# A change to a kernel

A Trainium2 kernel in raw Bass. Each change is traced through the code before it is run; then its result is given, and at the end why.

## The inputs

From the reference program:

~~~python
kernel_name = 'mk_prb_d1_jaxref_r8_18a394'
~~~

The reference program's inputs, by name, type and shape:

~~~text
L0_attn_x: float32 [8, 512, 128]
L0_attn_c_attn_w: float32 [384, 128]
L0_attn_c_attn_b: float32 [384]
L0_attn_q2l_w: float32 [32, 8]
L0_attn_q2l_b: float32 [32]
L0_attn_kv2l_w: float32 [32, 8]
L0_attn_kv2l_b: float32 [32]
L0_attn_l2o_w: float32 [8, 32]
L0_attn_l2o_b: float32 [8]
L0_attn_wqk_w: float32 [32, 32]
L0_attn_wqk_b: float32 [32]
L0_attn_cproj_w: float32 [128, 128]
L0_attn_cproj_b: float32 [128]
L0_ffn_router_w: float32 [7, 128]
L0_ffn_routing_bias: float32 [7]
L0_ffn_sw1: float32 [352, 128]
L0_ffn_sw2: float32 [128, 352]
L0_ffn_sw3: float32 [352, 128]
L0_ffn_ew1: float32 [7, 352, 128]
L0_ffn_ew2: float32 [7, 128, 352]
L0_ffn_ew3: float32 [7, 352, 128]
~~~

## The kernel

This version passes the check below. Parts that the changes do not touch are left out, as marked.

~~~python
import numpy as np
import concourse.bass as bass
from concourse import mybir
from contextlib import ExitStack
F32 = mybir.dt.float32
F32R = mybir.dt.float32r
BF16 = mybir.dt.bfloat16
I32 = mybir.dt.int32
U32 = mybir.dt.uint32
ALU = mybir.AluOpType
ACT = mybir.ActivationFunctionType
AX = mybir.AxisListType
B, T, C = 8, 512, 128
H = 16
HD = C // H
L = 32
I = 352
E = 7
P = 128
N = B * T
NT = N // P
HG = P // L
G_PER_PAIR = H // HG
PAIRS = B // 2
PT = 2 * T
QT = T // P
STEPS = PAIRS * H
GROUPS = STEPS // HG
SLOTS = 5
SBANKS = 3
KROWS = 3 * L
SROWS = KROWS + 2
VW = HD + 1
# ... lines 34 to 36 left out
IC = [P, P, I - 2 * P]
TC = 512
TT = TC // P
CHUNKS = N // TC
CW = C + 2
YRING = 4
ETILES = NT + E - 1
ETABLE = ETILES + 2
MASKED = -3.0e38
SCALE = float(L) ** -0.5
FIRST, LAST = -3, STEPS + 4
# ... lines 48 to 50 left out
TENSOR_ORDER = ('SSTSTTTSSTSTSTST', 'SSSTTTSTSTTSSSTT')
# ... lines 52 to 60 left out
XW = ETABLE // XL
KH, KL, QH, QL = range(4)
# ... lines 63 to 65 left out
    at, out = 0, {}
# ... lines 67 to 74 left out
LATE, LATE_W = columns(cosr=T, sinr=T, mask=T, wqk=P, wqk_b=1, lat_b=4)
# ... lines 76 to 78 left out
        part = np.asarray(parts[name], np.float32)
        out[:, where] = part.reshape(P, -1)
    return out
def key_tile(b, slot):
    return slot if b == 0 else QT - 1 - slot
# ... lines 84 to 91 left out
    mask = np.zeros((P, T), np.float32)
# ... lines 93 to 101 left out
        "cosr": np.tile(cos, (HG, 1)).astype(np.float32),
        "sinr": np.tile(sin * sign, (HG, 1)).astype(np.float32),
# ... lines 104 to 109 left out
def build(nc, d, out):
    ctx = ExitStack()
    with ctx:
        def keep(name, shape, dt):
            return ctx.enter_context(nc.sbuf_tensor(name, shape, dt))
        def sem(name):
            return ctx.enter_context(nc.semaphore(name))
        def under(*parts):
            with ExitStack() as below:
                return [below.enter_context(nc.sbuf_tensor(*part)) for part in parts]
        bank = [ctx.enter_context(nc.psum_tensor(f"bank{i}", [P, 512], F32)) for i in range(8)]
        latent = nc.dram_tensor("latent", [2, 2, C, N], F32, kind="Internal").ap()
        sorted_x = nc.dram_tensor("sorted_x", [ETABLE * P, CW], F32, kind="Internal").ap()
        early = keep("early", [P, EARLY_W], F32)
        tile_expert = keep("tile_expert", [P, ETABLE], I32)
        const_row = keep("const_row", [P, C], F32)
        w13H, = under(("w13H", [C, E, 2 * I], F32R))
        dkq = keep("dkq", [P, 4, 2, PT], F32R)
        attn_stack = ExitStack()
        with attn_stack:
            def sb(name, shape, dt):
                return attn_stack.enter_context(nc.sbuf_tensor(name, shape, dt))
            late = sb("late", [P, LATE_W], F32)
            wout = sb("wout", [C, C], F32)
            wl2 = sb("wl2", [KROWS, 4, P], F32R)
            v_all = sb("v_all", [P, NT, VB, VW], F32)
            w13, w2 = under(("w13", [C, E, 2 * I], F32), ("w2", [P, E, 3, C], F32))
# ... lines 137 to 156 stand in the diff
        rstd = sb("rstd", [P, NT], F32)
        shift = sb("shift", [P, NT], F32)
        fold = sb("fold", [P, FOLD_W], F32)
        shared = sb("shared", [P, SHARED_W], F32)
        wl2_raw = sb("wl2_raw", [KROWS, 4, P], F32)
# ... lines 162 to 174 left out
        hT = sb("hT", [P, 2, 3, TC], F32)
# ... lines 176 to 187 left out
        before, cnt, nt_e, end_e, off_e = (sb(name, [P, E], F32) for name in ("before", "cnt", "nt_e", "end_e",
                                                                             "off_e"))
        tot = pr
        tk1, tk2, tq1, tq2 = (dkq[:, kind, 1, :].bitcast(F32) for kind in range(4))
# ... lines 192 to 203 left out
        cosr, sinr, wqk = late[:, LATE["cosr"]], late[:, LATE["sinr"]], late[:, LATE["wqk"]]
        wqk_b, lat_b = late[:, LATE["wqk_b"]], late[:, LATE["lat_b"]]
# ... lines 206 to 219 left out
        wl_high, wl_low = sem("wl_high"), sem("wl_low")
        xc_high, xc_low = sem("xc_high"), sem("xc_low")
        qk_ready, qk_high, qk_low = sem("qk_ready"), sem("qk_high"), sem("qk_low")
        latent_out, stk_set = sem("latent_out"), [sem(f"stk_set{G}") for G in range(3)]
        fb_ready, fb_used = sem("fb_ready"), sem("fb_used")
        k0_added, k0_high, k0_low = sem("k0_added"), sem("k0_high"), sem("k0_low")
        q0_added, q0_ready, q0_high, q0_full, q0_low = (sem("q0_added"), sem("q0_ready"), sem("q0_high"),
                                                        sem("q0_full"), sem("q0_low"))
# ... lines 228 to 232 left out
        row_sorted = sem("row_sorted")
        VG = 3
# ... lines 235 to 242 stand in the diff
            @block.sync
# ... lines 244 to 250 stand in the diff
                sp.dma_start(wl2_raw[:], d["wl2"]).then_inc(wl2_in, 16)
                sp.dma_start(late[:], d["late"]).then_inc(late_in, 16)
                sp.wait_ge(pad_in, 16)
                for i in range(ETABLE // 4):
                    sp.dma_start(sorted_x[4 * P * i:4 * P * (i + 1), :].rearrange("(p a) c -> p a c", p=P),
                                 pad[:]).then_inc(pad_out, 16)
                def store_base(c):
# ... lines 258 to 278 stand in the diff
                            sp.dma_start(stk[L * r:L * (r + 1), 0, :, :].bitcast(F32),
                                         latent[hl, :, 2 * L:3 * L, 0:PT].rearrange("k i n -> i k n")
# ... lines 281 to 286 stand in the diff
                for G in range(3):
                    sp.wait_ge(stk_set[G], 48)
            @block.gpsimd
            def _(pool):
                nc.gpsimd.memset(v_all[:, :, :, HD], 1.0).then_inc(v_clear, 1)
                for s in range(CHUNKS):
# ... lines 293 to 301 left out
                def scatter(count):
                    for _ in range(count):
                        t = next(tiles)
                        pool.indirect_dma_start(sorted_x, bass.IndirectOffsetOnAxis(pos[:, t:t + 1], 0), xn[:, t, :],
                                                None).then_inc(row_sorted, 16)
                def add_halves(t1, t2, f, used, added):
                    half = slice(T * f, T * (f + 1))
                    pool.wait_ge(fb_used, used)
                    nc.gpsimd.tensor_tensor(t1[:, half], t1[:, half], t2[:, half], ALU.add).then_inc(added, 1)
                def low_half(kind, full, high, f, ready, low):
                    half = slice(T * f, T * (f + 1))
                    pool.wait_ge(ready, f + 1)
                    nc.gpsimd.tensor_tensor(dkq[:, kind, 0, half], full[:, half], dkq[:, high, 0, half].bitcast(F32),
                                            ALU.subtract).then_inc(low, 1)
                tiles = iter(range(NT))
                pool.wait_ge(pos_ready, 1)
# ... lines 318 to 336 stand in the diff
            @block.scalar
            def _(act):
                act.dma_start(early[:], d["early"]).then_inc(early_in, 16)
                def root(s):
                    act.wait_ge(var_ready, s + 1)
                    cols = slice(TT * s, TT * (s + 1))
# ... lines 343 to 424 left out
            def _(pe):
# ... lines 426 to 451 left out
                def fold_bias():
                    pe.wait_ge(m1_copied, 1)
                    for g in range(G_PER_PAIR):
                        last = nc.tensor.matmul(FB[:, C:C + 1], oproj[:, g, :], kvb, start=(g == 0),
                                                stop=(g == G_PER_PAIR - 1), skip_group_check=True)
                    last.then_inc(o_ready, 1)
                def fold_out():
                    pe.wait_ge(o_spread, 2)
                    nc.tensor.matmul(FB[:, 2 * C:3 * C], m1T[:], cprojT, start=True, stop=True,
                                     skip_group_check=True).then_inc(wout_ready, 1)
                def fold_const():
                    pe.wait_ge(wout_copied, 1)
                    nc.tensor.matmul(FB[:, 3 * C:4 * C], o_rep[:], cprojT, start=True, stop=False,
# ... lines 465 to 471 stand in the diff
                    if s:
                        values(s - 1)
                    if s in FOLDS:
                        FOLDS[s]()
# ... lines 476 to 479 left out
                def latents(c):
                    for k in range(2):
                        if c:
                            pe.wait_ge(qk_low, 2 * (c - 1) + k + 1)
                        split_product(QB[k][:], wq1H[:, k, :], wq1L[:, k, :], xcH[:, c % 2, :], xcL[:, c % 2, :]
                                      ).then_inc(qk_ready, 1)
# ... lines 486 to 489 left out
                def shared_hidden(c, k):
                    u = 3 * c + k
                    if u >= 2:
                        pe.wait_ge(sh_gate, u - 1)
                    for half in range(2):
                        cols = slice(half * I + P * k, half * I + P * k + IC[k])
                        last = split_product(HB[2 * (u % 2) + half][0:IC[k], :], w13sH[:, cols], w13sL[:, cols],
                                             xcH[:, c % 2, :], xcL[:, c % 2, :])
                    last.then_inc(sh_ready, 1)
                def project(c, place):
                    if (c, place) not in PROJECT:
                        return
                    n = PROJECT[c, place]
                    k, f, ab = PIECES[n]
                    if n == 0:
                        pe.wait_ge(stk_set[0], 48)
                        pe.wait_ge(wl_low, 1)
                        pe.wait_ge(pos_ready, 1)
                    else:
# ... lines 509 to 514 stand in the diff
                    if f:
                        pe.wait_ge(q0_full, f)
# ... lines 517 to 527 stand in the diff
                def prefix():
# ... lines 529 to 533 left out
                                     start=True, stop=True, skip_group_check=True).then_inc(prefix_ready, 1)
# ... lines 535 to 543 stand in the diff
                    shared_hidden(c, 0)
# ... lines 545 to 559 stand in the diff
                def norm_stats(s):
                    i = s
                    dve.wait_ge(x_in[i], 16)
                    for t in range(TT * i, TT * (i + 1)):
                        last = nc.vector.bn_stats(stats[:, t, :], x[:, i, t % TT, :])
                    last.then_inc(stats_ready, 1)
                    dve.wait_ge(stats_ready, s + 1)
                    for t in range(TT * i, TT * (i + 1)):
                        last = nc.vector.bn_aggr(mv[:, t, :], stats[:, t, :])
                    last.then_inc(mean_ready, 1)
# ... lines 570 to 579 left out
                def fold_heads():
                    dve.wait_ge(m1_ready, 1)
                    nc.vector.tensor_copy(m1T[:], FB[:, 0:C]).then_inc(m1_copied, 1)
                def fold_bias():
                    dve.wait_ge(o_ready, 1)
                    nc.vector.tensor_tensor(o_col[:], FB[:, C:C + 1], out_b, ALU.add).then_inc(o_spread, 1)
                    dve.wait_ge(o_spread, 1)
                    nc.vector.tensor_scalar(o_rep[:], ones, o_col[:, 0:1], None, ALU.mult).then_inc(o_spread, 1)
                def fold_out():
                    dve.wait_ge(wout_ready, 1)
                    nc.vector.tensor_copy(wout[:], FB[:, 2 * C:3 * C]).then_inc(wout_copied, 1)
                def fold_const():
# ... lines 592 to 598 stand in the diff
                for s in range(1, CHUNKS):
                    if s + 1 < CHUNKS:
                        norm_stats(s + 1)
                    inverse(s)
                    if s in FOLDS:
                        FOLDS[s]()
                dve.wait_ge(wq_high, 1)
# ... lines 606 to 614 stand in the diff
                    ins.then_inc(routed, 1)
                    dve.wait_ge(routed, chained[0])
                def clip_logits():
                    dve.wait_ge(v_copied, len(VGROUPS))
                    chain(nc.vector.tensor_tensor(lg[:], v_all[:, :, H, 0:E].rearrange("p t e -> p e t"),
                                                  router_b.unsqueeze(2).to_broadcast([P, E, NT]), ALU.add))
# ... lines 621 to 718 left out
                def shared_gate(c, k):
                    u = 3 * c + k
                    dve.wait_ge(sh_silu, u + 1)
                    if c >= 2:
                        dve.wait_ge(so_ready, c - 1)
                    nc.vector.tensor_tensor(hT[0:IC[k], c % 2, k, :], h1[0:IC[k], u % 2, :],
                                            HB[2 * (u % 2) + 1][0:IC[k], :], ALU.mult).then_inc(sh_gate, 1)
                def rope(c, place):
                    if (c, place) not in PROJECT:
                        return
                    n = PROJECT[c, place]
                    k, f, ab = PIECES[n]
                    half = slice(T * f, T * (f + 1))
                    if n == 0:
                        dve.wait_ge(late_in, 16)
                    dve.wait_ge(fb_ready, n + 1)
                    nc.vector.scalar_tensor_tensor(((tq1, tq2), (tk1, tk2))[k][ab][:, half], FB[:],
                                                   lat_b[:, 2 * k + ab:2 * k + ab + 1], (cosr, sinr)[ab],
                                                   ALU.add, ALU.mult).then_inc(fb_used, 1)
                def shared_add(c):
# ... lines 739 to 750 stand in the diff
                    latent_low(c)
# ... lines 752 to 759 stand in the diff
                    rope(c, 2)
# ... lines 761 to 773 stand in the diff
    yn = sb("yn", [P, 2, 2 * QT, C], F32)
    yT = sb("yT", [C, QT * P], F32)
    xres = sb("xres", [P, 2 * QT, C], F32)
    scratch = sb("scratch", [P, 2, T], BF16)
    mx = sb("mx", [P, 2, 2 * QT], F32)
# ... lines 779 to 791 left out
    cosr, sinr, mask = late[:, LATE["cosr"]], late[:, LATE["sinr"]], late[:, LATE["mask"]]
    wqk, wqk_b, lat_b = late[:, LATE["wqk"]], late[:, LATE["wqk_b"]], late[:, LATE["lat_b"]]
    S = bank[0:SBANKS]
# ... lines 795 to 808 stand in the diff
    st_ready, exp_done, cut_done, pv_done = sem("st_ready"), sem("exp_done"), sem("cut_done"), sem("pv_done")
# ... lines 810 to 821 left out
    XT, YE, GT = bank[4], bank[5], bank[6:8]
# ... lines 823 to 835 left out
        pair, part = (n - 20) // H, (n - 20) % H
# ... lines 837 to 845 left out
    with nc.Block() as block:
        @block.sync
        def _(sp):
            def fill(m):
                g, h, slot = m // HG, m % HG, m % SLOTS
                if h == 0 and g:
                    sp.wait_ge(kl_ready, 2 * g)
                    sp.wait_ge(qh_ready, 2 * g)
                    sp.wait_ge(ql_ready, 2 * g)
                if m >= SLOTS:
                    sp.wait_ge(st_ready, 8 * (m - SLOTS) + 8)
                rows = slice(L * h, L * (h + 1))
                for r, parts in enumerate((slice(KH, QH + 1, 2), slice(KH, QL + 1, 3), slice(KL, QH + 1))):
                    sp.dma_start(KQ[L * r:L * (r + 1), :, slot, :].bitcast(F32),
# ... lines 860 to 866 stand in the diff
                    sp.wait_ge(mxT_copied, m + 1)
                    for hl in range(2):
                        sp.dma_start(KQ[KROWS + hl:KROWS + hl + 1, 1, m % SLOTS, :].bitcast(F32),
                                     mxT[:, m % 2, hl, :].bitcast(F32)).then_inc(mx_in[m % 2], 16)
# ... lines 871 to 873 left out
            for half in range(2):
                sp.wait_ge(o_added, 2 * (PAIRS - 1) + half + 1)
# ... lines 876 to 879 left out
        def _(pool):
# ... lines 881 to 884 left out
            def add_q(G, f):
                half = slice(T * f, T * (f + 1))
                pool.wait_ge(pa_used, 8 * (G - 1) + 4 + 2 * f + 2)
                nc.gpsimd.tensor_tensor(tq1[:, half], tq1[:, half], tq2[:, half], ALU.add).then_inc(q_added, 1)
# ... lines 889 to 893 left out
            def low_q(G, f):
                half = slice(T * f, T * (f + 1))
                pool.wait_ge(qf_ready, 2 * (G - 1) + f + 1)
                nc.gpsimd.tensor_tensor(dkq[:, QL, G % 2, half], tq2[:, half], dkq[:, QH, G % 2, half].bitcast(F32),
                                        ALU.subtract).then_inc(ql_ready, 1)
            WORK = {(0, 0): (add_q, 1, 1),
# ... lines 900 to 904 left out
                    (3, -1): (add_q, 0, 0),
# ... lines 906 to 918 stand in the diff
                for slot in range(QT):
                    if 0 <= n < STEPS:
                        pool.wait_ge(exp_done, 8 * n + 2 * slot + 2)
                        step = min(PW[slot], PCOLS - PW[slot])
                        diag = prob[:, n % 4, slot, 0:2 * step].rearrange("p (b k) -> p b k", b=2)[:, :, 0:P]
# ... lines 924 to 938 left out
        def _(act):
            def high_k(G, f):
                half = slice(T * f, T * (f + 1))
                act.wait_ge(k_added, 2 * (G - 1) + f + 1)
                if G >= 2 and f == 0:
                    for m in range(HG * (G - 2), HG * (G - 1)):
                        act.wait_ge(filled[m % SLOTS], 48 * (m // SLOTS + 1))
                nc.scalar.copy(dkq[:, KH, G % 2, half], tk1[:, half]).then_inc(kh_ready, 1)
            def load_latents(G, r):
                pair, g = G // G_PER_PAIR, G % G_PER_PAIR
                if r == 0:
                    act.wait_ge(pa_ready, 8 * (G - 2))
                act.dma_start(stk[L * r:L * (r + 1), G % 2, :, :].bitcast(F32),
                             latent[(0, 0, 1)[r], :, L * g:L * (g + 1), PT * pair:PT * (pair + 1)
                                    ].rearrange("k i n -> i k n")).then_inc(stk_in[G % 2], 16)
# ... lines 954 to 959 left out
            def high_q(G, f):
                half = slice(T * f, T * (f + 1))
                act.wait_ge(wq_ready, 2 * (G - 1) + f + 1)
                nc.scalar.activation(dkq[:, QH, G % 2, half], M[:], ACT.Identity, bias=wqk_b).then_inc(qh_ready, 1)
            def full_q(G, f):
                half = slice(T * f, T * (f + 1))
                nc.scalar.activation(tq2[:, half], M[:], ACT.Identity, bias=wqk_b).then_inc(qf_ready, 1)
# ... lines 967 to 982 left out
            def load_w13(es):
                if es.start == 0:
                    act.wait_ge(pa_ready, 8 * GROUPS - 8)
                    act.wait_ge(kl_ready, 2 * GROUPS - 2)
                    act.wait_ge(wq_ready, 2 * GROUPS - 2)
# ... lines 988 to 1003 stand in the diff
                    load_latents(G + 1, part)
                if n in ROWS_AT:
                    load_rows(ROWS_AT[n])
                if n in W13_AT:
                    load_w13(slice(*W13_AT[n]))
# ... lines 1009 to 1071 left out
        def _(pe):
# ... lines 1073 to 1078 left out
            def value_round(pair, j, first, final):
# ... lines 1080 to 1087 left out
                for b in range(2):
                    cell, at = prob_at(b, j)
                    for hp in range(2):
                        q = 2 * b + hp
                        last = nc.tensor.matmul(Y[L * q:L * q + VW, c0:T],
# ... lines 1093 to 1095 left out
                if final:
                    last.then_inc(pv_done, 1)
            def project(G, part, ab):
                f = part % 2
                kd = 2 - 2 * (part // 2) + ab
# ... lines 1101 to 1111 stand in the diff
                nc.tensor.matmul(out_, wH, aL, start=False, stop=False)
                return nc.tensor.matmul(out_, wL, aH, start=False, stop=True)
            def x_transpose(t):
                if t % XW == 0:
                    pe.wait_ge(xs_in[t // XW], 16)
                if t == 0:
                    pe.wait_ge(exp_done, 8 * STEPS)
# ... lines 1119 to 1158 left out
            def scores(m, i):
                b = i % 2
                q = QT - 1 - key_tile(b, i // 2)
                w = max(P * (q + 1), 2 * P)
                k = 8 * m + i
                if i == 0:
                    pe.wait_ge(filled[m % SLOTS], 48 * (m // SLOTS + 1))
                if k >= SBANKS:
                    pe.wait_ge(s_max, k - SBANKS + 1)
                nc.tensor.matmul(S[k % SBANKS][:, 0:w], KQ[0:KROWS, 1, m % SLOTS, T * b + P * q:T * b + P * (q + 1)],
                                 KQ[0:KROWS, 0, m % SLOTS, T * b:T * b + w], start=True, stop=True).then_inc(s_ready, 1)
            def scores_by_key(n, i):
# ... lines 1171 to 1180 left out
                nc.tensor.matmul(ST[b][:, 0:T - q0], KQ[0:SROWS, 0, n % SLOTS, T * b + P * j:T * b + P * (j + 1)],
                                 KQ[0:SROWS, 1, n % SLOTS, T * b + q0:T * (b + 1)], start=True, stop=True
                                 ).then_inc(st_ready, 1)
            def latent_scores(G, f):
                pe.wait_ge(q_added, 2 * (G - 1) + f + 1)
# ... lines 1186 to 1194 stand in the diff
                if n == STEPS:
                    x_transpose(0)
                if n == STEPS + 2:
                    x_transpose(1)
                    hidden(0)
                kinds = TENSOR_ORDER[n % 2]
                for at in range(len(kinds) + 1):
                    m = n + 1
                    if at == MAX_T_AT[n % 2] and 0 <= m < STEPS:
                        pe.wait_ge(s_max, 8 * m + 8)
# ... lines 1205 to 1221 left out
                    if (n % 2, at) == SUMS_AT and pair is not None:
                        pe.wait_ge(y_copied, pair + 1)
                        m_free()
                        Z = M[:].rearrange("p (b q c) -> p q b c", b=2, q=QT)
# ... lines 1226 to 1230 left out
                    if at == OUT_AT[n % 2] and pair is not None:
                        m_free()
                        for t in range(QT):
                            last = nc.tensor.matmul(M[:, C * t:C * (t + 1)], yT[:, P * t:P * (t + 1)], wout[:],
                                                    start=True, stop=True, skip_group_check=True)
                        last.then_inc(out_ready, 1)
                        issued["o"] += 1
                    pair = values_of(n)
                    if (n % 2, at) in VALUES_AT and pair is not None:
                        for j, first, final in VALUES_AT[n % 2, at]:
# ... lines 1241 to 1247 stand in the diff
            x_transpose(2)
            pe.wait_ge(z_used, STEPS // 2)
            for half in range(2):
                for t in range(QT):
                    last = nc.tensor.transpose(bank[2 + half][:, P * t:P * (t + 1)],
                                               yn[:, (PAIRS - 1) % 2, QT * half + t, :], ident)
                last.then_inc(ynT_ready, 1)
            gate_transpose(0)
            for half in range(2):
                pe.wait_ge(ynT_copied, 2 * (PAIRS - 1) + half + 1)
                for t in range(QT):
                    last = nc.tensor.matmul((Y, M)[half][:, C * t:C * (t + 1)], (yT, ysb)[half][:, P * t:P * (t + 1)],
# ... lines 1260 to 1264 left out
            for t in range(2, ETILES + 2):
# ... lines 1266 to 1269 left out
                if t <= ETILES:
                    gate_transpose(t - 1)
# ... lines 1272 to 1279 stand in the diff
                t1, t2 = ((tk1, tk2), (tq1, tq2))[part // 2]
                kd = 2 - 2 * (part // 2) + ab
                if G > 1 and part // 2 == 0 and ab == 0:
                    dve.wait_ge(kl_ready, 2 * (G - 2) + f + 1)
                if G > 1 and part // 2 == 1 and ab == 0:
# ... lines 1285 to 1292 stand in the diff
                    dve.wait_ge(h_ready, t - 1)
                nc.vector.tensor_tensor(xsL[:, t % 2, :], XT[:, P * (t % 2):P * (t % 2 + 1)],
                                        xsH[:, t % 2, :].bitcast(F32), ALU.subtract).then_inc(xs_low, 1)
            def split_expert(e):
                if e == 0:
                    for m in range(STEPS - HG, STEPS):
                        dve.wait_ge(filled[m % SLOTS], 48 * (m // SLOTS + 1))
                dve.wait_ge(w13_in[W13_PART[e]], 16)
                nc.vector.tensor_copy(w13H[:, e, :], w13[:, e, :]).then_inc(w_high, 1)
                dve.wait_ge(w_high, e + 1)
# ... lines 1303 to 1311 stand in the diff
                    if (n, i) in SPLIT:
                        split_expert(SPLIT[n, i])
                    if n in (STEPS + 1, STEPS + 2) and i == 0:
                        low_xT(n - STEPS - 1)
                    m = n + 1
                    if i == MAX_LOW_AT[n % 2] and 0 <= m < STEPS:
                        dve.wait_ge(mxT_high, m + 1)
                        nc.vector.tensor_tensor(mxT[:, m % 2, 1, :], MXT, mxT[:, m % 2, 0, :].bitcast(F32),
                                                ALU.subtract).then_inc(mxT_copied, 1)
# ... lines 1321 to 1330 left out
                    if i == SUMS_USED_AT and pair is not None:
                        Z = M[:].rearrange("p (t h c) -> p t h c", t=2 * QT, h=2)
# ... lines 1333 to 1337 left out
                            dve.wait_ge(ynT_ready, 2 * (batches - 1))
# ... lines 1339 to 1359 stand in the diff
                    dve.wait_ge(silu_done, t + 1)
                    if t >= 2:
                        dve.wait_ge(gT_ready, t - 1)
                    nc.vector.tensor_tensor(gg[:, t % 2, :], g1[:, t % 2, :], bank[2 * (t % 2) + 1][:, 0:I], ALU.mult
                                            ).then_inc(gate_done, 1)
                if t % XW == 0:
                    last = min(t + XW, ETILES)
# ... lines 1367 to 1409 left out
    kinds = np.stack([block_diagonal(w.T, HG) for w in (q2l, q2l[swap], kv2l, kv2l[swap])], axis=1)
# ... lines 1411 to 1436 left out
        "wl2": np.tile(kinds, (3, 1, 1)),
# ... lines 1438 to 1449 left out
~~~

## The check

Each version is built for the chip and then run in the instruction-level simulator with its race detector on. The run must end, and the outputs must be finite and agree with the reference within bounds. A version can fail by a data race, a semaphore race, a deadlock, NaN or inf, wrong values, a read of memory that it has not written, or a refusal by the build. The simulator fills memory that was never written with NaN and refuses most reads of bytes that still belong to an earlier tile.

## Change 1, to the kernel above

~~~diff
--- before.py
+++ after.py
@@ -137,20 +137,25 @@
             w13L, = under(("w13L", [C, E, 2 * I], F32R))
             stk = sb("stk", [KROWS, 2, 2, PT], F32R)
             turns = [sb(name, [P, PT], F32) for name in ("tk1", "tk2", "tq1", "tq2")]
+            KQ_first, = under(("KQ_first", [P, 2, SLOTS, PT], F32R))
+            filled = [sem(f"filled{i}") for i in range(SLOTS)]
+            pa_ready, pa_used = sem("pa_ready"), sem("pa_used")
+            shared_state = (KQ_first, turns, filled, pa_ready, pa_used)
             base_out = [sem(f"base_out{i}") for i in range(OUT_SEMS)]
             prologue(nc, d, bank, sem, early, tile_expert, const_row, wout, wl2, v_all, late, stk, dkq, latent, sorted_x, out,
-                     base_out)
+                     base_out, shared_state)
             attention(nc, d, bank, sem, sb, early, late, wout, wl2, v_all, stk, turns, dkq, (w13, w13H, w13L, w2),
-                      latent, tile_expert, const_row, sorted_x, out, under, base_out)
+                      latent, tile_expert, const_row, sorted_x, out, under, base_out, shared_state)
 def prologue(nc, d, bank, sem, early, tile_expert, const_row, wout, wl2, v_all, late, stk, dkq, latent, sorted_x, out,
-             base_out):
+             base_out, shared_state):
+    KQ_first, turns, filled, pa_ready, pa_used = shared_state
     tmp = ExitStack()
     with tmp:
         def sb(name, shape, dt):
             return tmp.enter_context(nc.sbuf_tensor(name, shape, dt))
         x = sb("x", [P, CHUNKS, TT, C], F32)
+        xnT = sb("xnT", [C, N], F32)
         xn = sb("xn", [P, NT, CW], F32)
-        xnT = sb("xnT", [C, N], F32)
         stats = sb("stats", [P, NT, 6], F32)
         mv = sb("mv", [P, NT, 2], F32)
         sd = sb("sd", [P, NT], F32)
@@ -235,8 +240,10 @@
         VGROUPS = [list(range(NT))[k:k + VG] for k in range(0, NT, VG)]
         def groups_of(s):
             return [j for j, ts in enumerate(VGROUPS) if ts[-1] // TT == s]
+        def shared_bank(c):
+            return SY if c < CHUNKS - 1 else HB[0]
         PIECES = [(k, f, ab) for k in (1, 0) for f in range(2) for ab in range(2)]
-        PROJECT = {(3, 2): 0, (4, 1): 1, (4, 2): 2, (5, 1): 3, (5, 2): 4, (6, 0): 5, (6, 1): 6, (6, 2): 7}
+        PROJECT = {(c, place): 2 * (c - 3) + place - 1 for c in range(3, 7) for place in (1, 2)}
         XT, VBK, HB, QB, SY, FB = bank[0:2], bank[2:4], bank[0:4], bank[4:6], bank[6], bank[7]
         X3 = d["x"].rearrange("(t p) c -> p t c", p=P)
         with nc.Block() as block:
@@ -244,7 +251,7 @@
             def _(sp):
                 for i in range(CHUNKS):
                     sp.dma_start(x[:, i, :, :], X3[:, TT * i:TT * (i + 1), :]).then_inc(x_in[i], 16)
-                    if i == 2:
+                    if i == 0:
                         sp.dma_start(fold[:], d["fold"]).then_inc(fold_in, 16)
                 sp.dma_start(shared[:], d["shared"]).then_inc(shared_in, 16)
                 sp.dma_start(pad[:], d["pad"]).then_inc(pad_in, 16)
@@ -258,21 +265,23 @@
                     sp.wait_ge(so_added, c + 1)
                     sp.dma_start(out[TC * c:TC * (c + 1), :].rearrange("(t p) c -> p t c", p=P),
                                  x[:, c, :, :]).then_inc(base_out[c % OUT_SEMS], 16)
+                def load_latents(G):
+                    for r, hl in enumerate((0, 0, 1)):
+                        sp.dma_start(stk[L * r:L * (r + 1), G, :, :].bitcast(F32),
+                                     latent[hl, :, L * G:L * (G + 1), 0:PT].rearrange("k i n -> i k n")
+                                     ).then_inc(stk_set[G], 16)
                 for c in range(CHUNKS):
                     cols = slice(TC * c, TC * (c + 1))
+                    if c == 2:
+                        sp.wait_ge(latent_out, 64)
+                        load_latents(0)
                     sp.wait_ge(qk_high, 2 * c + 2)
                     sp.wait_ge(qk_low, 2 * c + 2)
-                    if c == 2:
-                        sp.wait_ge(latent_out, 64)
                     for hl, tile in enumerate((qkH, qkL)):
                         sp.dma_start(latent[hl, :, :, cols].rearrange("k c n -> c k n"), tile[:].bitcast(F32)
                                      ).then_inc(latent_out, 16)
-                    if c in (2, 5):
-                        G = (2, 5).index(c)
-                        for r, hl in enumerate((0, 0, 1)):
-                            sp.dma_start(stk[L * r:L * (r + 1), G, :, :].bitcast(F32),
-                                         latent[hl, :, L * G:L * (G + 1), 0:PT].rearrange("k i n -> i k n")
-                                         ).then_inc(stk_set[G], 16)
+                    if c == 5:
+                        load_latents(1)
                     if c == CHUNKS - 1:
                         sp.wait_ge(fb_ready, len(PIECES))
                         for r, hl in enumerate((0, 0, 1)):
@@ -281,6 +290,16 @@
                                          ).then_inc(stk_set[2], 16)
                     if c:
                         store_base(c - 1)
+                sp.wait_ge(xc_high, CHUNKS)
+                sp.wait_ge(xc_low, CHUNKS)
+                for i in range(2):
+                    sp.wait_ge(base_out[i], 32)
+                sp.wait_ge(k0_low, 2)
+                sp.wait_ge(q0_high, 2)
+                sp.wait_ge(q0_low, 2)
+                for r, parts in enumerate((slice(KH, QH + 1, 2), slice(KH, QL + 1, 3), slice(KL, QH + 1))):
+                    sp.dma_start(KQ_first[L * r:L * (r + 1), :, 0, :].bitcast(F32),
+                                 dkq[0:L, parts, 0, :].bitcast(F32)).then_inc(filled[0], 16)
                 store_base(CHUNKS - 1)
                 sp.wait_ge(latent_out, 32 * CHUNKS)
                 sp.wait_ge(late_in, 16)
@@ -318,19 +337,19 @@
                 pool.wait_ge(weights_set, 1)
                 pool.wait_ge(ids_set, 1)
                 pool.wait_ge(pad_out, 16 * (ETABLE // 4))
-                scatter(12)
+                scatter(11)
                 add_halves(tk1, tk2, 0, 2, k0_added)
-                scatter(6)
+                scatter(7)
                 add_halves(tk1, tk2, 1, 4, k0_added)
-                scatter(4)
+                scatter(5)
                 add_halves(tq1, tq2, 0, 6, q0_added)
                 low_half(KL, tk1, KH, 0, k0_high, k0_low)
-                scatter(2)
+                scatter(3)
                 add_halves(tq1, tq2, 1, 8, q0_added)
                 low_half(KL, tk1, KH, 1, k0_high, k0_low)
-                scatter(8)
                 low_half(QL, tq2, QH, 0, q0_full, q0_low)
                 low_half(QL, tq2, QH, 1, q0_full, q0_low)
+                scatter(6)
                 pool.wait_ge(row_sorted, 16 * NT)
                 pool.wait_ge(k0_low, 2)
                 pool.wait_ge(q0_low, 2)
@@ -465,7 +484,7 @@
                                      skip_group_check=True)
                     nc.tensor.matmul(FB[:, 3 * C:4 * C], cbv, wout[:], start=False, stop=True,
                                      skip_group_check=True).then_inc(const_ready, 1)
-                FOLDS = {2: fold_heads, 4: fold_bias, 5: fold_out, 7: fold_const}
+                FOLDS = {0: fold_heads, 4: fold_bias, 6: fold_out}
                 pe.wait_ge(early_in, 16)
                 for s in range(CHUNKS):
                     transposes(s)
@@ -509,6 +528,16 @@
                         pe.wait_ge(fb_used, n)
                     nc.tensor.matmul(FB[:], wl2[:, 2 * k + ab, :], stk[:, 0, k, T * f:T * (f + 1)], start=True, stop=True
                                      ).then_inc(fb_ready, 1)
+                def project_next(n):
+                    part, ab = n // 2, n % 2
+                    k, f = 1 - part // 2, part % 2
+                    if n == 0:
+                        pe.wait_ge(stk_set[1], 48)
+                        pe.wait_ge(qk_low, 2 * CHUNKS)
+                    if n >= 2:
+                        pe.wait_ge(pa_used, n - 1)
+                    nc.tensor.matmul(QB[n % 2][:], wl2[:, 2 * k + ab, :], stk[:, 1, k, T * f:T * (f + 1)], start=True,
+                                     stop=True).then_inc(pa_ready, 1)
                 def query_product(f):
                     pe.wait_ge(q0_added, f + 1)
                     pe.wait_ge(fb_used, len(PIECES))
@@ -517,11 +546,11 @@
                     nc.tensor.matmul(FB[:], wqk, tq1[:, T * f:T * (f + 1)], start=True, stop=True).then_inc(q0_ready, 1)
                 def shared_out(c):
                     pe.wait_ge(sh_gate, 3 * c + 3)
-                    if c:
+                    if 0 < c < CHUNKS - 1:
                         pe.wait_ge(so_added, c)
                     for t in range(TT):
                         for k in range(3):
-                            last = nc.tensor.matmul(SY[:, C * t:C * (t + 1)], hT[0:IC[k], c % 2, k, P * t:P * (t + 1)],
+                            last = nc.tensor.matmul(shared_bank(c)[:, C * t:C * (t + 1)], hT[0:IC[k], c % 2, k, P * t:P * (t + 1)],
                                                     w2s[0:IC[k], k, :], start=(k == 0), stop=(k == 2),
                                                     skip_group_check=True)
                     last.then_inc(so_ready, 1)
@@ -535,9 +564,6 @@
                 pe.wait_ge(xt_copied, CHUNKS)
                 pe.wait_ge(v_copied, len(VGROUPS))
                 for c in range(CHUNKS):
-                    if c:
-                        pe.wait_ge(xc_low, c + 1)
-                        latents(c)
                     project(c, 0)
                     if c == 0:
                         pe.wait_ge(ws_low, 1)
@@ -545,15 +571,30 @@
                     if c == 1:
                         prefix()
                     project(c, 1)
+                    if c == CHUNKS - 1:
+                        break
                     shared_hidden(c, 1)
+                    if c + 1 < CHUNKS:
+                        pe.wait_ge(xc_low, c + 2)
+                        latents(c + 1)
+                    if c == 0:
+                        fold_const()
                     shared_hidden(c, 2)
                     project(c, 2)
-                    if c == 7:
-                        query_product(1)
                     if c:
                         shared_out(c - 1)
-                    if c == 6:
+                    if c == CHUNKS - 2:
                         query_product(0)
+                project_next(0)
+                shared_hidden(CHUNKS - 1, 1)
+                project_next(1)
+                query_product(1)
+                shared_out(CHUNKS - 2)
+                project_next(2)
+                project_next(3)
+                shared_hidden(CHUNKS - 1, 2)
+                for n in range(4, 8):
+                    project_next(n)
                 shared_out(CHUNKS - 1)
             @block.vector
             def _(dve):
@@ -592,7 +633,7 @@
                     dve.wait_ge(const_ready, 1)
                     nc.vector.tensor_tensor(const_row[:], FB[:, 3 * C:4 * C], cproj_b, ALU.add
                                             ).then_inc(const_copied, 1)
-                FOLDS = {4: fold_heads, 6: fold_bias, 7: fold_out}
+                FOLDS = {3: fold_heads, 7: fold_bias}
                 norm_stats(0)
                 inverse(0)
                 norm_stats(1)
@@ -606,9 +647,6 @@
                 nc.vector.tensor_tensor(wq1L[:].rearrange("p k c -> p (k c)"), wq1,
                                         wq1H[:].rearrange("p k c -> p (k c)").bitcast(F32), ALU.subtract
                                         ).then_inc(wq_low, 1)
-                dve.wait_ge(wl_high, 1)
-                nc.vector.tensor_tensor(wl2[L:2 * L, :, :], wl2_raw[L:2 * L, :, :], wl2[L:2 * L, :, :].bitcast(F32),
-                                        ALU.subtract).then_inc(wl_low, 1)
                 chained = [0]
                 def chain(ins):
                     chained[0] += 1
@@ -739,12 +777,22 @@
                     dve.wait_ge(so_ready, c + 1)
                     for t in range(TT * c, TT * (c + 1)):
                         row = x[:, c, t % TT, :]
-                        last = nc.vector.scalar_tensor_tensor(row, SY[:, C * (t % TT):C * (t % TT + 1)],
+                        last = nc.vector.scalar_tensor_tensor(row, shared_bank(c)[:, C * (t % TT):C * (t % TT + 1)],
                                                               w_shared[:, t:t + 1], row, ALU.mult, ALU.add)
                     last.then_inc(so_added, 1)
+                def rope_next(n):
+                    part, ab = n // 2, n % 2
+                    half = slice(T * (part % 2), T * (part % 2 + 1))
+                    kd = 2 - 2 * (part // 2) + ab
+                    dve.wait_ge(pa_ready, n + 1)
+                    nc.vector.scalar_tensor_tensor(turns[n // 4 * 2 + ab][:, half], QB[n % 2][:], lat_b[:, kd:kd + 1],
+                                                   (cosr, sinr)[ab], ALU.add, ALU.mult).then_inc(pa_used, 1)
                 low(0)
-                fold_const()
+                fold_out()
                 clip_logits()
+                dve.wait_ge(wl_high, 1)
+                nc.vector.tensor_tensor(wl2[L:2 * L, :, :], wl2_raw[L:2 * L, :, :], wl2[L:2 * L, :, :].bitcast(F32),
+                                        ALU.subtract).then_inc(wl_low, 1)
                 for c in range(CHUNKS):
                     if c + 1 < CHUNKS:
                         low(c + 1)
@@ -752,8 +800,12 @@
                     rope(c, 0)
                     route(c, 0)
                     shared_gate(c, 0)
+                    if c == CHUNKS - 1:
+                        break
                     rope(c, 1)
                     route(c, 1)
+                    if c == 0:
+                        fold_const()
                     shared_gate(c, 1)
                     route(c, 2)
                     shared_gate(c, 2)
@@ -761,13 +813,23 @@
                     route(c, 3)
                     if c:
                         shared_add(c - 1)
+                rope_next(0)
+                shared_gate(CHUNKS - 1, 1)
+                rope_next(1)
+                shared_add(CHUNKS - 2)
+                rope_next(2)
+                rope_next(3)
+                shared_gate(CHUNKS - 1, 2)
+                for n in range(4, 8):
+                    rope_next(n)
                 shared_add(CHUNKS - 1)
 def attention(nc, d, bank, sem, sb, early, late, wout, wl2, v_all, stk, turns, dkq, expert_weights, latent, tile_expert,
-              const_row, sorted_x, out, under, base_out):
+              const_row, sorted_x, out, under, base_out, shared_state):
     _, g1 = under(("before_g1", [P, (SLOTS - 1) * PT], F32), ("g1", [P, 2, I], F32))
     _, gg = under(("before_gg", [P, (2 * SLOTS - 1) * PT], F32), ("gg", [P, 2, I], F32))
-    KQ = sb("KQ", [P, 2, SLOTS, PT], F32R)
-    tk1, tk2, tq1, tq2 = turns
+    KQ = shared_state[0]
+    sb("KQ_room", [P, 2, SLOTS, PT], F32R)
+    _, (tk1, tk2, tq1, tq2), filled, pa_ready, pa_used = shared_state
     w13, w13H, w13L, w2 = expert_weights
     prob = sb("prob", [P, 4, QT, PCOLS], F32)
     ysb = sb("ysb", [P, T], F32)
@@ -795,14 +857,10 @@
     ST = bank[SBANKS:SBANKS + 2]
     Y, PA, M = bank[5], bank[6], bank[7]
     MXT = M[0:2 * QT, 0:P]
-    def projected(G, part, ab):
-        return PA if G > 1 else (PA, ST[0], ST[1])[(2 * part + ab) % 3]
     y_clear, minus_set, ones_set = sem("y_clear"), sem("minus_set"), sem("ones_set")
     stk_in = [sem(f"stk_in{i}") for i in range(2)]
-    pa_ready, pa_used = sem("pa_ready"), sem("pa_used")
     k_added, q_added, kh_ready, kl_ready = sem("k_added"), sem("q_added"), sem("kh_ready"), sem("kl_ready")
     wq_ready, qh_ready, qf_ready, ql_ready = sem("wq_ready"), sem("qh_ready"), sem("qf_ready"), sem("ql_ready")
-    filled = [sem(f"filled{i}") for i in range(SLOTS)]
     mx_in = [sem(f"mx_in{i}") for i in range(2)]
     s_ready, s_max = sem("s_ready"), sem("s_max")
     mxT_ready, mxT_high, mxT_copied = sem("mxT_ready"), sem("mxT_high"), sem("mxT_copied")
@@ -860,7 +918,6 @@
                                  dkq[rows, parts, g % 2, :].bitcast(F32)).then_inc(filled[slot], 16)
             for i in range(OUT_SEMS):
                 sp.wait_ge(base_out[i], 16 * CHUNKS // OUT_SEMS)
-            fill(0)
             for n in range(FIRST, LAST):
                 m = n + 1
                 if 0 <= m < STEPS:
@@ -906,13 +963,14 @@
                     (3, 0): (low_k, 0, 0)}
             def turn(n, slot):
                 G, part = chunk(n)
-                if (part, slot) in WORK:
+                if (part, slot) in WORK and (n, slot) != (FIRST, 0):
                     op, back, f = WORK[part, slot]
                     if live(G - back):
                         op(G - back, f)
+            add_q(1, 0)
+            add_q(1, 1)
             add_k(1, 0)
             add_k(1, 1)
-            add_q(1, 0)
             low_k(1, 0)
             for n in range(FIRST, LAST):
                 turn(n, -1)
@@ -988,16 +1046,16 @@
                     act.wait_ge(ql_ready, 2 * GROUPS - 2)
                 act.dma_start(w13[:, es, :], d["w13"][:, es, :]).then_inc(w13_in[W13_PART[es.start]], 16)
             ROWS_AT, W2_AT = {4: 3, 20: 4, 51: 0, 53: 1, 55: 2}, 62
+            high_q(1, 0)
+            full_q(1, 0)
+            for f in range(2):
+                high_k(1, f)
             act.wait_ge(minus_set, 1)
             for i in range(OUT_SEMS):
                 act.wait_ge(base_out[i], 16 * CHUNKS // OUT_SEMS)
             act.dma_start(KQ[KROWS:SROWS, 0, :, :].bitcast(F32).rearrange("h s (a n) -> h (s a) n", n=T),
                           ysb[0:SROWS - KROWS, :].unsqueeze(1).to_broadcast([SROWS - KROWS, SLOTS * PT // T, T])
                           ).then_inc(ones_set, 16)
-            for f in range(2):
-                high_k(1, f)
-            high_q(1, 0)
-            full_q(1, 0)
             for n in range(FIRST, LAST):
                 G, part = chunk(n)
                 if part < 3 and live(G + 1):
@@ -1101,11 +1159,8 @@
                 use = 8 * (G - 1) + 2 * part + ab
                 if part == 0 and ab == 0 and G >= 3:
                     pe.wait_ge(stk_in[G % 2], 48 * ((G - 1) // 2))
-                if G >= 2:
-                    pe.wait_ge(pa_used, use)
-                elif use >= 3:
-                    pe.wait_ge(pa_used, use - 2)
-                nc.tensor.matmul(projected(G, part, ab)[:], wl2[:, kd, :], stk[:, G % 2, 1 - part // 2, T * f:T * (f + 1)], start=True,
+                pe.wait_ge(pa_used, use)
+                nc.tensor.matmul(PA[:], wl2[:, kd, :], stk[:, G % 2, 1 - part // 2, T * f:T * (f + 1)], start=True,
                                  stop=True).then_inc(pa_ready, 1)
             def split_product(out_, wH, wL, aH, aL):
                 nc.tensor.matmul(out_, wH, aH, start=True, stop=False)
@@ -1186,9 +1241,8 @@
                 m_free()
                 nc.tensor.matmul(M[:], wqk, tq1[:, T * f:T * (f + 1)], start=True, stop=True).then_inc(wq_ready, 1)
                 issued["wq"] += 1
-            for part in range(4):
-                for ab in range(2):
-                    project(1, part, ab)
+            for i in range(8):
+                scores(0, i)
             latent_scores(1, 0)
             for n in range(FIRST, LAST):
                 G, part = chunk(n)
@@ -1241,7 +1295,7 @@
                             value_round(pair, j, first, final)
                     if at < len(kinds):
                         i = kinds[:at].count(kinds[at])
-                        if kinds[at] == "S" and 0 <= n + 2 < STEPS:
+                        if kinds[at] == "S" and 1 <= n + 2 < STEPS:
                             scores(n + 2, i)
                         if kinds[at] == "T" and 0 <= n < STEPS:
                             scores_by_key(n, i)
@@ -1272,8 +1326,6 @@
                 last_product(t - 2)
         @block.vector
         def _(dve):
-            nc.vector.memset(ysb[0:SROWS - KROWS, :], -1.0).then_inc(minus_set, 1)
-            nc.vector.memset(Y[:], 0.0).then_inc(y_clear, 1)
             def rope(G, part, ab):
                 f = part % 2
                 half = slice(T * f, T * (f + 1))
@@ -1285,8 +1337,21 @@
                     dve.wait_ge(wq_ready, 2 * (G - 2) + f + 1)
                     dve.wait_ge(ql_ready, 2 * (G - 2) + f + 1)
                 dve.wait_ge(pa_ready, 8 * (G - 1) + 2 * part + ab + 1)
-                nc.vector.scalar_tensor_tensor((t1, t2)[ab][:, half], projected(G, part, ab)[:], lat_b[:, kd:kd + 1], (cosr, sinr)[ab],
+                nc.vector.scalar_tensor_tensor((t1, t2)[ab][:, half], PA[:], lat_b[:, kd:kd + 1], (cosr, sinr)[ab],
                                                ALU.add, ALU.mult).then_inc(pa_used, 1)
+            def row_max(m, i):
+                b = i % 2
+                q = QT - 1 - key_tile(b, i // 2)
+                w = P * (q + 1)
+                k = 8 * m + i
+                dve.wait_ge(s_ready, k + 1)
+                if k >= 2:
+                    dve.wait_ge(s_max, k - 1)
+                if i == 0 and m >= 2:
+                    dve.wait_ge(mxT_ready, m - 1)
+                nc.vector.tensor_tensor_reduce(scratch[:, i % 2, 0:w], S[k % SBANKS][:, 0:w], mask[:, T - w:T],
+                                               1.0, MASKED, ALU.add, ALU.max,
+                                               mx[:, m % 2, QT * b + q:QT * b + q + 1]).then_inc(s_max, 1)
             def low_xT(t):
                 dve.wait_ge(xs_high, t + 1)
                 if t >= 2:
@@ -1303,9 +1368,10 @@
                 nc.vector.tensor_tensor(w13L[:, e, :], w13[:, e, :], w13H[:, e, :].bitcast(F32), ALU.subtract
                                         ).then_inc(w_low, 1)
             SPLIT = {(62, 2): 0, (62, 4): 1, (62, 6): 2, (63, 1): 3, (63, 3): 4, (63, 5): 5, (64, 1): 6}
-            for part in range(4):
-                for ab in range(2):
-                    rope(1, part, ab)
+            for i in range(8):
+                row_max(0, i)
+            nc.vector.memset(ysb[0:SROWS - KROWS, :], -1.0).then_inc(minus_set, 1)
+            nc.vector.memset(Y[:], 0.0).then_inc(y_clear, 1)
             for n in range(FIRST, LAST):
                 G, part = chunk(n)
                 for i in range(9):
@@ -1339,21 +1405,8 @@
                         o = yn[:, batches % 2, :, HD * head:HD * (head + 2)].rearrange("p t (h d) -> p t h d", h=2)
                         nc.vector.tensor_tensor(o, Z[:, :, :, 0:HD], rz[:].unsqueeze(3).to_broadcast([P, 2 * QT, 2, HD]),
                                                 ALU.mult).then_inc(z_used, 1)
-                    if i < 8 and 0 <= n + 2 < STEPS:
-                        m = n + 2
-                        b = i % 2
-                        q = QT - 1 - key_tile(b, i // 2)
-                        w = P * (q + 1)
-                        k = 8 * m + i
-                        dve.wait_ge(s_ready, k + 1)
-                        if k >= 2:
-                            dve.wait_ge(s_max, k - 1)
-                        if i == 0 and m >= 2:
-                            dve.wait_ge(mxT_ready, m - 1)
-                        nc.vector.tensor_tensor_reduce(scratch[:, i % 2, 0:w], S[k % SBANKS][:, 0:w], mask[:, T - w:T],
-                                                       1.0, MASKED, ALU.add, ALU.max,
-                                                       mx[:, m % 2, QT * b + q:QT * b + q + 1]
-                                                       ).then_inc(s_max, 1)
+                    if i < 8 and 1 <= n + 2 < STEPS:
+                        row_max(n + 2, i)
             dve.wait_ge(xres_in, 32 * PAIRS)
             for t in range(ETILES + 2):
                 if t < ETILES:
~~~

### Trace

1. The hunks in order.
- `build`: `KQ_first` through `under`; `filled`, `pa_ready`, `pa_used` move there and are handed on.
- Prologue SBUF: `xnT` now precedes `xn`.
- `shared_bank` (SY or HB[0]); `PROJECT` rescheduled to places 1 and 2 of chunks 3 to 6.
- SP: `fold` loads earlier; `load_latents` for G 0 and 1; three DMAs into `KQ_first` slot 0.
- Pool: the scatter counts change.
- PE and DVE prologue: folds moved, latents one chunk ahead, last chunk split, `project_next`/`rope_next` added on QB, `turns`, `stk[:,1]`.
- Attention: `KQ` aliases `KQ_first`; `fill(0)`, the `project(1,..)` loop and `rope(1,..)` loop removed; `scores(0)`, `row_max(0)` put first; Pool and Act openings reordered; PA alone for G>=2.

2. Address of `KQ_first`. It takes the address after `turns` and gives it back; `x`, the first tensor of the prologue, lands there. In `attention`, g1 and gg are also `under`, so `KQ_room` lands at that same address. Size: 2*5*1024*4 = 40960 bytes. Below it in the prologue: x is 8*4*128*4 = 16384, xnT 4096*4 = 16384, then xn. Slot 0 of index 0 is bytes 0..4096, x chunks 0 and 1. Slot 0 of index 1 is bytes 20480..24576, xnT columns 1024..2047. The swap of xn and xnT puts that second piece in xnT; before the swap it would have hit xn, which the scatters read.

3. Does the early DMA overwrite live data? x chunks 0 and 1 are last read by `store_base(0)` and `store_base(1)`. The wait is `base_out[i]` at 32 for i in 0, 1, with stores 0..6 issued. `OUT_SEMS` is left out. With four semaphores, base_out[0] carries chunks 0 and 4 and base_out[1] chunks 1 and 5, so 32 is the full count of both; the Trainium skill's DMA page says that only the full count means that data has landed. Two semaphores would make 32 ambiguous, eight would never reach it. The total waited for elsewhere, `16 * CHUNKS // OUT_SEMS`, is 32 at four, which fits the literal.

4. xnT readers: the splits to xcH and xcL, waited for by `xc_high` and `xc_low` at CHUNKS, and the value products on PE, which precede the latents SP has waited for through `qk_high`. Source: `dkq[0:L, parts, 0, :]`. `k0_low` 2 covers KH and KL, `q0_low` 2 and `q0_high` 2 cover QL and QH. The slices equal `fill(0)` with g = h = 0. This closes, subject to OUT_SEMS.

5. Latent loads. At SP c=2, `latent_out` 64 is waited for with only chunks 0 and 1 stored (32 each), so it is exact. `0:PT` is chunks 0 and 1. G=1 at c=5 is covered by the same wait. G=2 rewrites stk slot 0 after `fb_ready` 8. No fault.

6. Folds. PE at s=0 runs fold_heads; DVE copies at s=3; PE fold_bias at s=4 waits `m1_copied`. PE fold_out at s=6 waits `o_spread` 2, given by DVE at s=7. Is that circular? DVE's s=7 needs inverse(7), not a PE step after transposes(6) that shows in print; the gap of one was 5 against 6 before, but that alone is no proof, and Act's order is left out. DVE fold_out follows low(0). PE fold_const at c=0 follows latents(1); it waits `wout_copied`, already supplied. DVE fold_const stands after route(0,1) and before shared_gate(0,1). hidden(1,0), u=3, waits `sh_gate` 2, so all later PE use of FB follows the DVE read. Closed for bank 7.

7. Latents one ahead. At c, PE waits `xc_low` c+2, given by DVE low(c+1) at the head of its iteration c. `qk_low` 2c+k+1 is latent_low(c), also at its head. Neither needs hidden(c,2). The xcH buffer for c+1 needs hidden(c-1,2), already issued. No cycle in the printed lines.

8. Projections. `PROJECT` gives (3,1):0, (3,2):1, up to (6,2):7. PE project(c,1) stands after hidden(c,0), DVE rope(c,1) after shared_gate(c,0); place 2 matches likewise. n=0 waits `pos_ready`. DVE rope(3,1) waits `fb_ready` 1, so `pos_ready` must come from DVE no later than route(3,0). Before, it could come as late as route(3,2). The route body is left out, so this order rests on unseen lines.

9. Last chunk. PE: p0, hidden(7,1), p1, query_product(1), shared_out(6), p2, p3, hidden(7,2), p4..p7, shared_out(7). DVE: r0, gate(7,1), r1, add(6), r2, r3, gate(7,2), r4..r7, add(7). p0 waits `qk_low` 16, so both QB banks have been read. p2 waits `pa_used` 1, p3 waits 2; r1 comes after gate(7,1), which needs hidden(7,1), issued before p1. hidden(7,2), u=23, waits `sh_gate` 22, which is gate(7,1). The two orders agree. query_product(1) now precedes hidden(7,2) and waits `q0_full` 1; Act must give it before its silu of u=23. That Act order is left out.

10. shared_out(7) writes HB[0]. u=22 used HB[0], HB[1]; u=23 uses HB[2], HB[3]. `sh_gate` 24 follows the silus and gates, so bank 0 has no other user left. DVE add(7) reads HB[0] after `so_ready` 8. Clean.

11. Pool. Scatter counts: 11+7+5+3+6 = 32 = NT. QL halves now precede scatter(6); they wait `q0_full`, which needs query_product, needing `q0_added` 2, issued earlier on the same queue. No cycle.

12. `turns` in the prologue. r0..r3 write turns[0], turns[1] (keys), r4..r7 turns[2], turns[3] (queries); kd = 2,3 then 0,1, matching `wl2[:, 2 * k + ab]`. The prologue's own tk1 to tq2 are `dkq[:, kind, 1, :]`, different bytes. w13 overlaps stk and turns but loads after `pa_ready` 8*GROUPS-8, the same total, now split over two blocks.

13. Attention opening. `pa_ready` and `pa_used` stand at 8; project(2,0,0) waits `pa_used` 8. add_q(1,0) waits 6, add_q(1,1) waits 8: both met. The turn at (FIRST, 0) was add_q(1,1), if chunk(-3) is group 2 part 0 as the removed preamble implies; it is skipped, so no double add. PE scores(0,0..7) need `filled[0]` 48 and, from k=3, `s_max` k-2 from row_max(0), which DVE runs first. Then latent_scores(1,0) waits `q_added` 1. Act runs high_q, full_q, then high_k; Pool gives both q adds, then the k adds, and low_k waits `kh_ready`. No cycle.

14. scores(0) reads rows 0..95 of slot 0, all written by the three DMAs. The ones rows 96..97 are read only by scores_by_key, and their DMA touches other partitions. The loops skip m=0 by `1 <= n + 2`. row_max(0) uses mask, which is part of late, and scratch and mx, whose old bytes are prologue buffers behind the block's end. The Y and ysb memsets, now later, keep `y_clear` and `minus_set`. The removed waits (`use - 2`) go with the ST banks.

15. Weighing. No fault shows in the printed lines. The riskiest new access is the DMA into `KQ_first` slot 0 over x and xnT, closed by `sp.wait_ge(base_out[i], 32)` and the two `CHUNKS` waits. What stays open is a hang through unseen order: `pos_ready` against rope(3,1), and Act's `q0_full` against silu(7,2). The forecast is a pass, with deadlock the leading alternative.

Verdict before the run: it passes the check (chance of passing: 73 in 100).

### Result

The version passed the check.

## Why change 1 passed

A near version read memory that it had not written, or went out of bounds:

~~~text
RuntimeError: Attempt to read data for sbuf tensor KQ (id: 70) accessed memory that's potentially conflicting with
  - KQ_first (line 119, 
~~~

From that version to this one:

~~~diff
--- before.py
+++ after.py
@@ -828,5 +828,6 @@
     _, g1 = under(("before_g1", [P, (SLOTS - 1) * PT], F32), ("g1", [P, 2, I], F32))
     _, gg = under(("before_gg", [P, (2 * SLOTS - 1) * PT], F32), ("gg", [P, 2, I], F32))
-    KQ = sb("KQ", [P, 2, SLOTS, PT], F32R)
+    KQ = shared_state[0]
+    sb("KQ_room", [P, 2, SLOTS, PT], F32R)
     _, (tk1, tk2, tq1, tq2), filled, pa_ready, pa_used = shared_state
     w13, w13H, w13L, w2 = expert_weights
~~~

The weakest place is the memory that the prologue fills for the attention block. SP's DMAs write slot 0 under the name `KQ_first`, and `scores(0, i)` reads `KQ[0:KROWS, 1, m % SLOTS, ...]` with no fill of its own, because `fill(0)` is gone. `KQ = shared_state[0]` keeps this right: writer and reader use one tensor handle, while `sb("KQ_room", ...)` only holds the same bytes so that no later allocation takes them.

The near version differs in just those lines. There `KQ = sb("KQ", [P, 2, SLOTS, PT], F32R)` made a second tensor, by the layout over the same bytes, and the simulator refused a read "for sbuf tensor KQ" as "potentially conflicting with" `KQ_first`. The rule comes from the message and the stated check: most reads of bytes last written under one tensor are refused when made through another. The address was likely right in both; only the name differed, so a chip, which sees addresses, would likely not notice (not run).

The second risk is the DMA landing on `x` chunks 0 and 1 and part of `xnT` inside the prologue. The waits on `base_out[i]`, `xc_high` and `xc_low`, and the swap of `xn` with `xnT`, keep that clean.

The trace in hindsight. The forecast was right. The overlay was decided in steps 2 to 4: 40960 bytes, slot 0 on `x` chunks 0 and 1 and on `xnT` columns 1024 to 2047, and the waits that free them. Step 2 saw that `KQ_room` takes the same address, but neither it nor step 14 said that the shared handle is what makes the read legal; the near version failed on exactly that. One statement is false: step 9 takes `sh_gate` 22 for gate(7,1), but gate u gives the count u + 1, so 22 is gate(7,0), u=21, the last earlier user of HB[2] and HB[3]. hidden(7,2) thus waits for an earlier gate than the step says, and its conclusion that the two orders agree still holds. Steps 3, 6, 8 and 9 rested on left-out lines: `OUT_SEMS`, Act's order, the route body. The pass settles, for the simulator, the doubts about `pos_ready` before rope(3,1) and `q0_full` before the last silu: no deadlock arose.

To carry over. When one block's DMA prefills a buffer that a later block reads at the same address, check that the read goes through the handle that was written, and that every earlier user of those bytes is waited for.
